# A change to a kernel

A Trainium2 kernel in raw Bass. Each change is traced through the code before it is run; then its result is given, and at the end why.

## The inputs

From the reference program:

~~~python
kernel_name = 'mk_gnn_ffn_d1_gnn_r8_b538a9'
_drawn_inputs = setup_inputs
def setup_inputs(seed: int=0):
    np.random.seed(seed)
    _w = jnp.asarray
    def _rec_inputs():
        import jax
        import jax.numpy as jnp
        _gk = jax.random.key(seed)
        x = -6.415e-05 + 1 * jax.random.normal(jax.random.fold_in(_gk, 1), (2500, 512), jnp.float32)
        src = jax.random.randint(jax.random.fold_in(_gk, 2), (80000,), 0, 2500, jnp.int32)
        dst = jax.random.randint(jax.random.fold_in(_gk, 3), (80000,), 0, 2500, jnp.int32)
        _o = jnp.argsort(dst, stable=True)
        src = src[_o]
        dst = dst[_o]
        return (x, src, dst)
    x, src, dst = _rec_inputs()
    def _L0_gnn_setup():
        import jax, jax.numpy as jnp
        import numpy as np
        N_NODES = 2500
        key = jax.random.key(seed)
        ks = jax.random.split(key, 6)
        d = 512
        E = 80000
        x = jax.random.normal(ks[0], (N_NODES, d), dtype=jnp.float32)
        edge_index = jax.random.randint(ks[1], (2, E), 0, N_NODES, dtype=jnp.int64)
        s = 1.0 / np.sqrt(d)
        W1 = jax.random.uniform(ks[2], (d, d), jnp.float32, -s, s)
        b1 = jax.random.uniform(ks[3], (d,), jnp.float32, -s, s)
        W2 = jax.random.uniform(ks[4], (d, d), jnp.float32, -s, s)
        b2 = jax.random.uniform(ks[5], (d,), jnp.float32, -s, s)
        return {'x': x, 'edge_index': edge_index, 'W1': W1, 'b1': b1, 'W2': W2, 'b2': b2}
    _L0_gnn_all = _L0_gnn_setup()
    _L0_gnn_in = {k: v for k, v in _L0_gnn_all.items() if k in ('W1', 'b1', 'W2', 'b2')}
    del _L0_gnn_all
    def _L0_ffn_setup():
        import jax, jax.numpy as jnp
        import numpy as np
        B, L, D, H, E, K = (8, 1024, 512, 256, 8, 2)
        SCALE = 0.02
        key = jax.random.key(seed)
        ks = jax.random.split(key, 6)
        return {'x': jax.random.normal(ks[0], (B, L, D), dtype=jnp.float32), 'Wg': jax.random.normal(ks[1], (D, E), dtype=jnp.float32) * SCALE, 'W1': jax.random.normal(ks[2], (E, D, H), dtype=jnp.float32) * SCALE, 'b1': jax.random.normal(ks[3], (E, H), dtype=jnp.float32) * SCALE, 'W2': jax.random.normal(ks[4], (E, H, D), dtype=jnp.float32) * SCALE, 'b2': jax.random.normal(ks[5], (E, D), dtype=jnp.float32) * SCALE}
    _L0_ffn_all = _L0_ffn_setup()
    _L0_ffn_in = {k: v for k, v in _L0_ffn_all.items() if k in ('Wg', 'W1', 'b1', 'W2', 'b2')}
    del _L0_ffn_all
    return {'x': x, 'src': src, 'dst': dst, 'L0_gnn_W1': _L0_gnn_in['W1'], 'L0_gnn_b1': _L0_gnn_in['b1'], 'L0_gnn_W2': _L0_gnn_in['W2'], 'L0_gnn_b2': _L0_gnn_in['b2'], 'L0_ffn_Wg': _L0_ffn_in['Wg'], 'L0_ffn_W1': _L0_ffn_in['W1'], 'L0_ffn_b1': _L0_ffn_in['b1'], 'L0_ffn_W2': _L0_ffn_in['W2'], 'L0_ffn_b2': _L0_ffn_in['b2']}
def setup_inputs(seed=0):
    import zlib
    import numpy as np
    out = dict(_drawn_inputs(seed))
    spreads = {}
    factors = {'L0_gnn_b1': 8.0, 'L0_gnn_b2': 3.601, 'L0_ffn_b1': 36.336, 'L0_ffn_b2': 6.562}
    for name, (base, spread) in spreads.items():
        noise = np.random.default_rng([zlib.crc32(name.encode()), seed]).standard_normal(out[name].shape)
        drawn = base * np.exp(spread * noise) if base else spread * noise
        out[name] = jnp.asarray(drawn.astype(out[name].dtype))
    for name, factor in factors.items():
        out[name] = (out[name] * factor).astype(out[name].dtype)
    return out
~~~

## The kernel

This version passes the check below. Parts that the changes do not touch are left out, as marked.

~~~python
from contextlib import ExitStack
import concourse.bass as bass
from concourse import mybir
F32 = mybir.dt.float32
F32R = mybir.dt.float32r
F16 = mybir.dt.float16
BF16 = mybir.dt.bfloat16
I32 = mybir.dt.int32
U32 = mybir.dt.uint32
ALU = mybir.AluOpType
ACT = mybir.ActivationFunctionType
AX = mybir.AxisListType
N, D, E = 2500, 512, 80000
P = 125
T = N // P
KC = D // 128
CH = 128
NCH = E // CH
CPP = NCH // P
W = 20
NW = N // W
MW = W * T
HW = W // 2
MH = MW // 2
KS = 4
SL = 2 * KS
FULL = 255
ROWS = 640
G = 5
GN = N // G
WG = NW // G
RING = 4
NE, H, HC = 8, 256, 2
B = 256
NB = (2 * N + NE * (B - 1)) // B
MOST = -(-N // B)
SPREAD = 8
NT = 2 * (NB + 1)
PAD = 512
SCALE = 32768.0
XB = 3
RAWS = 3
HALF = T // 4
BATCHES = ((0, 2), (2, 5), (5, 10), (10, 15), (15, 20))
ZF = 4
FLAWS_AT, ROWS_AT, FLAG_AT = 5, 7, 8
CUTS = (slice(0, 112), slice(112, P))
FAR = -1.0e4
EPS = 1e-5
ROUND = 12582912.0
EXPONENT = 255 << 23
LEAST, MOST_W = 2.0 ** -100, 2.0 ** 100
def gnn_moe(nc, x, src, dst, gW1, gb1, gW2, gb2, Wg, eW1, eb1, eW2, eb2, out):
    ctx = ExitStack()
    with ctx:
        def sem(name):
            return ctx.enter_context(nc.semaphore(name))
        def allocator(stack):
            return lambda name, shape, dt: stack.enter_context(nc.sbuf_tensor(name, shape, dt))
        edge_rows = nc.dram_tensor("edge_rows", [ROWS, 2 * CH], F32).ap()
        spans_d = nc.dram_tensor("spans_d", [2, NCH], F32).ap()
        xt_d = nc.dram_tensor("xt_d", [N, D], F32).ap()
        range_d = nc.dram_tensor("range_d", [1, 2 * NW + 1], I32).ap()
        counts_d = nc.dram_tensor("counts_d", [2, 128, T, N], BF16).ap()
# ... lines 65 to 77 left out
        sb = allocator(graph)
# ... lines 79 to 89 left out
        counts = sb("counts", [128, 2, T, GN], BF16)
        gather = ExitStack()
        slot_rows = allocator(gather)("slot_rows", [NW, SL, 2 * CH], F32)
        dst_next = allocator(gather)("dst_next", [P, 2, CPP * CH], I32)
        gather.close()
        closing = ExitStack()
        last_hi, last_lo = (allocator(closing)(n, [128, KC, GN], F32R) for n in ("last_hi", "last_lo"))
        closing.close()
        hot_key = sb("hot_key", [128, RING, SL, MH], F16)
        hot_lo = sb("hot_lo", [128, RING, SL, 128], F16)
        b1_col = sb("b1_col", [128, KC], F32)
        w1_scale = sb("w1_scale", [128, KC], F32)
        b2_row = sb("b2_row", [P, D], F32)
        key_w = sb("key_w", [128, NW, SL, 2], F16)
        lo_w = sb("lo_w", [128, NW, SL, 2], F16)
        iota_key = sb("iota_key", [128, MH], F16)
        iota_lo = sb("iota_lo", [128, 128], F16)
        win_base = sb("win_base", [128, 2, NW], F32)
        self_row = sb("self_row", [128, 255], F16)
        self_cols = sb("self_cols", [128, MW], F16)
        early = ExitStack()
        sb = allocator(early)
        x_in = sb("x_in", [P, 2 * HALF, D], F32)
        first_use = ExitStack()
        W1_size = allocator(first_use)("W1_size", [128, KC, D], F32)
        first_use.close()
        W2_raw = sb("W2_raw", [128, KC, D], F32)
        W1_sb = sb("W1_sb", [128, KC, D], F32)
        W1_most = sb("W1_most", [128, D], F32)
        w1_most = sb("w1_most", [128, KC], F32)
        w1_inverse = sb("w1_inverse", [128, KC], F32)
        xn = sb("xn", [P, 3, D], F32)
        xT = sb("xT", [128, 2, KC * P], F32)
        z = sb("z", [P, ZF, D], F32)
        stat1 = sb("stat1", [P, T, 6], F32)
        mv1 = sb("mv1", [P, T, 2], F32)
        std1 = sb("std1", [P, T], F32)
        rstd1 = sb("rstd1", [P, T], F32)
        shift1 = sb("shift1", [P, T], F32)
        dst_i = sb("dst_i", [P, CPP * CH], I32)
        src_i = sb("src_i", [P, CPP * CH], I32)
        edge_a = sb("edge_a", [P, CPP, CH], F32)
        edge_rows_sb = sb("edge_rows_sb", [P, CPP, 2, CH], F32)
        pad_rows = sb("pad_rows", [ROWS - NCH, 2 * CH], F32)
        spans = sb("spans", [P, 2, CPP], F32)
        spans_b = sb("spans_b", [NW, 2, NCH], F32)
        hit = sb("hit", [NW, 2, NCH], F32)
        chunk_up = sb("chunk_up", [NW, NCH], F32)
# ... lines 138 to 145 left out
        slot_i = sb("slot_i", [NW, 2, KS], I32)
        early.close()
        late = ExitStack()
        sb = allocator(late)
# ... lines 150 to 161 left out
        sb = allocator(ffn)
# ... lines 163 to 196 left out
        sb = allocator(route)
        before = sb("before", [P, P], F16)
# ... lines 199 to 218 left out
        ends_before = sb("ends_before", [1, NB, NE], F32)
        route.close()
        work = ExitStack()
        sb = allocator(work)
        xg = sb("xg", [128, XB, 2, D], F32)
        x_now = sb("x_now", [128, 2, D], F32)
        xT_hi, xT_lo = (sb(n, [128, KC, B], F32R) for n in ("xT_hi", "xT_lo"))
        b2_now = sb("b2_now", [128, 2, D], F32)
        parts = ExitStack()
        token_part = allocator(parts)("token_part", [P, 2 * T, 2, NT], F16)
        parts.close()
        he = sb("he", [128, HC, B], F32)
        he_hi, he_lo = (sb(n, [128, HC, B], F32R) for n in ("he_hi", "he_lo"))
        y = sb("y", [128, 2, 2, D], F32)
        work.close()
        ffn.close()
        psum = ctx.enter_context(nc.psum_tensor("psum", [128, 8, 512], F32))
        WIN, AGG, SM = 0, 2, 6
        TURNED = (WIN, WIN + 1, AGG + 2, AGG + 3)
        names = (
            "dst_in src_in next_blank next_in x_in_a x_in_b x_in_c x_in_d w1_in w2_in small_in tables spans_ready keys_ready "
            "spans_out spans_in rows_out idx_ready gathered rows_turned rows_used w1_size_ready w1_most_ready w1_turned w1_inverse_ready w1_spread w1_scaled "
            "stats_ready std_ready rstd_ready xn_ready xn_turned xn_T_ready z_done z_hi_ready z_ready z_lo_ready "
            "w2_hi_ready w_split flaws_ready flaws_done range_ready range_out range_in bounds_step bounds_ready bounds_out bounds_in "
            "gen_cleared gen_turned gen_taken gen_free gen_ready gen_win gen_half gen_split gen_stored gen_saved counts_in rest_in "
            "hot_ready win_done counts_ready counts_final agg_main agg_done relu_ready h1_hi_ready h1_split "
            "mlp2_done x2_ready std2_ready xt_ready res_in_a res_in_b res_in_c res_in_d res_sum x2_out_a x2_out_b x2_out_c x2_out_d xt_turned xt_T_ready gate_done "
            "gate_taken top_ready topi_ready dve_step act_step pool_step "
            "spare_out x2_landed route_tables chosen_ready ranked slots_known at_tile_ready parts_ready spread_ready spread_done tokens_ready "
            "shifted_ready exp_ready score_parts score_spread targets_ready "
            "ew_in_a ew_in_b ew_in_c w1_hi_ready w_hi_ready w_lo_ready eb_in b2_in_a b2_in_b xg_in_a xg_in_b xg_in_c x_now_ready turned xT_hi_ready xT_ready up_done "
            "gelu_ready he_ready down_done y0_taken y1_taken y_scaled waits_known rows_free y_out_a y_out_b").split()
        S = {n: sem(n) for n in names}
        block = ctx.enter_context(nc.Block())
        x_tiles = x.rearrange("(p t) d -> p t d", t=T)
        x_in_sems = [S["x_in_a"], S["x_in_b"], S["x_in_c"], S["x_in_d"]]
        res_in = [S["res_in_" + c] for c in "abcd"]
        x2_out = [S["x2_out_" + c] for c in "abcd"]
# ... lines 257 to 260 left out
        def stepper(eng, s):
            count = [0]
            def step(ins):
                ins.then_inc(s, 1)
                count[0] += 1
                eng.wait_ge(s, count[0])
            return step
        def counted(t):
            return WG * max(t - FLAG_AT, 0) // (T - 1 - FLAG_AT)
        def load_half(eng, n):
            for cut in CUTS:
                eng.dma_start(x_in[cut, HALF * (n % 2):HALF * (n % 2 + 1)], x_tiles[cut, HALF * n:HALF * (n + 1)]).then_inc(x_in_sems[n], 16)
        @block.sync
        def _(sp):
# ... lines 275 to 278 left out
            sp.wait_ge(S["spans_ready"], 1)
            sp.dma_start(spans_d.rearrange("a (p c) -> p a c", p=P), spans[:]).then_inc(S["spans_out"], 16)
            sp.wait_ge(S["tables"], 1)
            sp.dma_start(edge_rows[NCH:ROWS, :], pad_rows[:]).then_inc(S["rows_out"], 16)
            sp.wait_ge(S["keys_ready"], 1)
            for cut in CUTS:
                sp.dma_start(edge_rows[0:NCH, :].rearrange("(p c) e -> p (c e)", p=P)[cut],
                             edge_rows_sb[cut].rearrange("p c a e -> p (c a e)")).then_inc(S["rows_out"], 16)
            sp.wait_ge(S["spans_out"], 16)
            sp.dma_start(spans_b[:], spans_d.rearrange("(o a) c -> o a c", o=1).broadcast_to([NW, 2, NCH])).then_inc(S["spans_in"], 16)
            sp.wait_ge(S["next_blank"], 1)
            row = CPP * CH
            for n, ahead in enumerate((1, FULL)):
                sp.dma_start(dst_next[0:P - 1, n], dst[ahead:ahead + (P - 1) * row].rearrange("(p e) -> p e", e=row))\
                  .then_inc(S["next_in"], 16)
                sp.dma_start(dst_next[P - 1:P, n, 0:row - ahead], dst[ahead + (P - 1) * row:E].rearrange("(o e) -> o e", o=1))\
                  .then_inc(S["next_in"], 16)
            sp.wait_ge(S["xn_ready"], HALF)
            load_half(sp, 2)
            sp.wait_ge(S["range_ready"], 2)
# ... lines 299 to 316 left out
            def store(g, q):
                n = 4 * g + q
                rows = slice(n * P, (n + 1) * P)
                sp.wait_ge(S["xt_ready"], n + 1)
                for cut in CUTS:
                    sp.dma_start(out[rows, :][cut], x2[cut, q]).then_inc(x2_out[q], 16)
                    sp.dma_start(xt_d[rows, :][cut], xt[cut, q]).then_inc(x2_out[q], 16)
            def load_residual(g, q):
                for cut in CUTS:
                    sp.dma_start(x_res[cut, q], x[(4 * g + q) * P:(4 * g + q + 1) * P, :][cut]).then_inc(res_in[q], 16)
            def group_counts(n, g):
                return counts[:, g % 2], counts_d[n, :, :, g * GN:(g + 1) * GN]
            def load_expert(e):
                if e >= RAWS:
                    sp.wait_ge(S["w_hi_ready"], e - RAWS + 1)
                    sp.wait_ge(S["w_lo_ready"], e - RAWS + 1)
                sp.dma_start(w_raw[:, e % RAWS, 0].rearrange("p (k h) -> p k h", k=KC),
                             eW1[e].rearrange("(k p) h -> p k h", p=128)).then_inc(ew_in[e % RAWS], 16)
                sp.dma_start(w_raw[:, e % RAWS, 1].rearrange("p (k h) -> p k h", k=HC),
                             eW2[e].rearrange("(k p) h -> p k h", p=128)).then_inc(ew_in[e % RAWS], 16)
            sp.wait_ge(S["xn_ready"], 2 * HALF)
            load_half(sp, 3)
            sp.dma_start(out[N:N + PAD, :], x[0:PAD, :]).then_inc(S["spare_out"], 16)
            for it in range(G + 1):
# ... lines 341 to 353 left out
                if it < G:
                    sp.wait_ge(S["counts_ready"], WG * (it + 1))
                    with sp.If(flag > 0):
                        sp.dma_start(*group_counts(0, it)).then_inc(S["counts_in"], 16)
# ... lines 358 to 374 left out
            def load_bias(k):
                expert = sp.value_load(expert_i[0:1, k:k + 1], min_val=0, max_val=NE - 1)
                if k >= 2:
                    sp.wait_ge(S["y0_taken"], k)
                    sp.wait_ge(S["y1_taken"], k)
                sp.dma_start(b2_now[:, k % 2], eb2[bass.ds(expert, 1), :].broadcast_to([128, D])).then_inc(b2_in[k % 2], 16)
            def let_add(k):
                if k == 3:
                    sp.wait_ge(S["waits_known"], 1)
                if k >= 2:
                    sp.wait_ge(y_out[k % 2], 32 * (k // 2))
                if k in (1, 2):
                    sp.wait_ge(y_out[(k - 1) % 2], 32)
                elif k >= 3:
                    landed = sp.value_load(landed_i[0:1, k:k + 1], min_val=32, max_val=32 * NB)
                    sp.wait_ge(y_out[(k - 1) % 2], landed)
                sp.sem_inc(S["rows_free"], 1)
# ... lines 392 to 404 left out
        def _(pool):
# ... lines 406 to 434 left out
            def low_parts(a, b):
                for t in range(a, b):
                    pool.wait_ge(S["z_ready"], t + 1)
                    pool.wait_ge(S["z_hi_ready"], t + 1)
                    pool.tensor_tensor(z_lo[:, t], z[:, t % ZF], z_hi[:, t], ALU.subtract).then_inc(S["z_lo_ready"], 1)
            low_parts(0, 3)
            pool.wait_ge(S["idx_ready"], 1)
            pool.wait_ge(S["rows_out"], 48)
            for k in range(SL):
                pool.indirect_dma_start(out=slot_rows[:, k], out_offset=None, in_=edge_rows[:, :],
                                        in_offset=bass.IndirectOffsetOnAxis(ap=slot_i[:, k // KS, k % KS:k % KS + 1], axis=0),
                                        bounds_check=ROWS - 1).then_inc(S["gathered"], 16)
            low_parts(3, T)
            for k in range(KC):
# ... lines 449 to 451 left out
            def split_low(e):
                pool.wait_ge(S["w_hi_ready"], e + 1)
                pool.tensor_tensor(w1_lo[e][:], w_raw[:, e % RAWS, 0].rearrange("p (k h) -> p k h", k=KC), w1_hi[e][:].bitcast(F32), ALU.subtract)
                pool.tensor_tensor(w2_lo[e][:], w_raw[:, e % RAWS, 1].rearrange("p (k h) -> p k h", k=HC), w2_hi[e][:].bitcast(F32), ALU.subtract)\
                    .then_inc(S["w_lo_ready"], 1)
            pool.wait_ge(S["small_in"], 48)
            for g in range(G):
                for m in range(KC if g < G - 1 else 0):
                    pool.wait_ge(S["h1_hi_ready"], 4 * g + m + 1)
                    pool.tensor_tensor(h1_lo[:, m], h1[:, m], h1_hi[:, m].bitcast(F32), ALU.subtract).then_inc(S["h1_split"], 1)
                for q in range(4):
                    pool.wait_ge(res_in[q], 32 * (g + 1))
# ... lines 464 to 481 left out
            def gather(k):
                if k >= XB:
                    pool.wait_ge(S["x_now_ready"], k - XB + 1)
                for i in range(2):
                    pool.indirect_dma_start(out=xg[:, k % XB, i], out_offset=None, in_=xt_d[:, :],
                                            in_offset=bass.IndirectOffsetOnAxis(ap=token_i[:, 2 * k + i:2 * k + i + 1], axis=0)).then_inc(xg_in[k % XB], 16)
            def add_rows(k):
                pool.wait_ge(S["rows_free"], k + 1)
                for i in range(2):
                    pool.wait_ge(S["y_scaled"], 2 * k + i + 1)
                    pool.indirect_dma_start(out=out[:, :], in_=y[:, k % 2, i], in_offset=None,
                                            out_offset=bass.IndirectOffsetOnAxis(ap=target_i[:, 2 * k + i:2 * k + i + 1], axis=0),
                                            compute_op=ALU.add).then_inc(y_out[k % 2], 16)
# ... lines 495 to 505 left out
        def _(act):
            step = stepper(act, S["act_step"])
            act.dma_start(W1_sb[:], gW1.rearrange("(k p) n -> p k n", p=128)).then_inc(S["w1_in"], 16)
            for n in range(2):
                load_half(act, n)
# ... lines 511 to 513 left out
            act.wait_ge(S["w1_in"], 16)
            act.activation(W1_size[:], W1_sb[:], ACT.Abs).then_inc(S["w1_size_ready"], 1)
            act.wait_ge(S["tables"], 2)
            def roots(b):
                a, end = BATCHES[b]
                act.wait_ge(S["stats_ready"], b + 1)
                act.activation(std1[:, a:end], mv1[:, a:end, 1], ACT.Sqrt, bias=eps_t[0:P, 0:1]).then_inc(S["std_ready"], 1)
            def normal_rows(t):
                act.wait_ge(S["rstd_ready"], [t < end for _, end in BATCHES].index(True) + 1)
                if t >= 3:
                    act.wait_ge(S["xn_turned"], t - 2)
                act.activation(xn[:, t % 3], x_in[:, t % (2 * HALF)], ACT.Identity, scale=rstd1[:, t:t + 1], bias=shift1[:, t:t + 1])\
                   .then_inc(S["xn_ready"], 1)
            def normal_columns(t):
                act.wait_ge(S["xn_turned"], t + 1)
                if t >= 2:
                    act.wait_ge(S["z_done"], t - 1)
                act.activation(xT[:, t % 2], psum[:, SM + t % 2, 0:KC * P], ACT.Copy).then_inc(S["xn_T_ready"], 1)
            def split_z(t):
                act.wait_ge(S["z_done"], t + 1)
                act.activation(z_hi[:, t], psum[0:P, AGG + t % 2], ACT.Copy).then_inc(S["z_hi_ready"], 1)
                if t >= ZF:
                    act.wait_ge(S["z_lo_ready"], t - ZF + 1)
                act.activation(z[:, t % ZF], psum[0:P, AGG + t % 2], ACT.Copy).then_inc(S["z_ready"], 1)
            def take_counts(w):
                act.wait_ge(S["win_done"], w + 1)
                it, place = w // WG, W * (w % WG)
                if w % WG == 0 and it >= 2:
                    act.wait_ge(S["agg_done"], it - 1)
                act.activation(counts[:, it % 2, :, place:place + W], psum[:, WIN + w % 2, 0:MW].rearrange("p (w h) -> p h w", w=W),
                               ACT.Copy).then_inc(S["counts_ready"], 1)
            def std2(g, q):
                act.wait_ge(S["x2_ready"], 4 * g + q + 1)
                act.activation(ln2[:, q % 2, 8:9], ln2[:, q % 2, 7:8], ACT.Sqrt, bias=eps_t[0:P, 0:1]).then_inc(S["std2_ready"], 1)
            def gate_rows(g, q):
                n = 4 * g + q
                bank = WIN + q % 2 if g == G - 1 else SM if q == 2 else SM + 1
                act.wait_ge(S["xt_turned"], n + 1)
                if g >= 1:
                    act.wait_ge(S["gate_done"], n - 3)
                act.activation(gate_x[:, q], psum[:, bank, 0:KC * P], ACT.Copy).then_inc(S["xt_T_ready"], 1)
            def relu(g, m):
                if m == 0:
                    act.wait_ge(S["agg_done"], g + 1)
                    if g == 0:
                        act.wait_ge(S["w_split"], 1)
                    if g >= 1:
                        act.wait_ge(S["h1_split"], 4 * g)
                act.activation(h1[:, m], psum[:, AGG + m, 0:GN], ACT.Relu, bias=b1_col[:, m:m + 1], scale=w1_scale[:, m:m + 1])\
                   .then_inc(S["relu_ready"], 1)
            def relu_high(g, m):
                if g < G - 1 and g >= 1:
                    act.wait_ge(S["mlp2_done"], 4 * g)
                act.wait_ge(S["relu_ready"], 4 * g + m + 1)
                act.activation((last_hi if g == G - 1 else h1_hi)[:, m], h1[:, m], ACT.Copy).then_inc(S["h1_hi_ready"], 1)
            def split_high_up(e):
                act.wait_ge(ew_in[e % RAWS], 32 * (e // RAWS + 1))
                act.activation(w1_hi[e][:], w_raw[:, e % RAWS, 0].rearrange("p (k h) -> p k h", k=KC), ACT.Copy).then_inc(S["w1_hi_ready"], 1)
            def split_high_down(e):
                act.activation(w2_hi[e][:], w_raw[:, e % RAWS, 1].rearrange("p (k h) -> p k h", k=HC), ACT.Copy).then_inc(S["w_hi_ready"], 1)
            def split_high(e):
                split_high_up(e)
                split_high_down(e)
            roots(0)
            normal_rows(0)
            normal_rows(1)
            roots(1)
            normal_columns(0)
            for t in range(T):
                for b in (2, 3, 4):
                    if t + 4 == BATCHES[b][0]:
                        roots(b)
                if t + 2 < T:
                    normal_rows(t + 2)
                if t + 1 < T:
                    normal_columns(t + 1)
                split_z(t)
                for w in range(counted(t - 1), counted(t)):
                    take_counts(w)
            act.dma_start(W2_raw[:], gW2.rearrange("(k p) n -> p k n", p=128)).then_inc(S["w2_in"], 16)
            act.wait_ge(S["small_in"], 48)
            for it in range(1, G + 1):
                g = it - 2
                if 0 <= g:
                    for m in range(KC):
                        relu(g, m)
                    for m in range(KC):
                        relu_high(g, m)
                for j in range(WG):
                    if it < G:
                        take_counts(WG * it + j)
                    if it == 1 and 8 <= j < 8 + KC:
                        if j == 8:
                            act.wait_ge(S["w2_in"], 16)
                        act.activation(W2_hi[:, j - 8], W2_raw[:, j - 8], ACT.Copy).then_inc(S["w2_hi_ready"], 1)
                    for at, back, q in ((2, 1, 3), (6, 0, 0), (12, 0, 1), (17, 0, 2)):
                        if j == at and 0 <= g - back:
# ... lines 611 to 639 left out
            act.wait_ge(S["at_tile_ready"], 1)
            act.activation(token_part[:, :, 0], at_tile[:], ACT.Copy, scale=iota_p[:]).then_inc(S["parts_ready"], 1)
            def turned_high(k):
                for i in range(2):
                    act.wait_ge(S["turned"], 2 * k + i + 1)
                    act.activation(xT_hi[:, :, i * 128:(i + 1) * 128], psum[:, i].rearrange("p (c n) -> p c n", c=KC), ACT.Copy)\
                       .then_inc(S["xT_hi_ready"], 1)
            def take_block(k):
                act.wait_ge(xg_in[k % XB], 32 * (k // XB + 1))
                if k >= 1:
                    act.wait_ge(S["turned"], 2 * k)
                act.activation(x_now[:], xg[:, k % XB], ACT.Copy).then_inc(S["x_now_ready"], 1)
            take_block(0)
            turned_high(0)
# ... lines 654 to 678 left out
        def _(dve):
# ... lines 680 to 685 left out
            dve.tensor_reduce(spans[:, 1], dst_v, AX.X, ALU.max).then_inc(S["spans_ready"], 1)
            dve.wait_ge(S["w1_size_ready"], 1)
            step(dve.tensor_tensor(W1_most[:], W1_size[:, 0], W1_size[:, 1], ALU.max))
            step(dve.tensor_tensor(W1_most[:], W1_most[:], W1_size[:, 2], ALU.max))
            dve.tensor_tensor(W1_most[:], W1_most[:], W1_size[:, 3], ALU.max).then_inc(S["w1_most_ready"], 1)
            dve.wait_ge(S["src_in"], 32)
            step(dve.tensor_scalar(lo_part, src_v, 1.0 / T, 0.5 / T - 0.5, ALU.mult, ALU.add))
            step(dve.tensor_scalar(lo_part, lo_part, ROUND, ROUND, ALU.add, ALU.subtract))
            step(dve.scalar_tensor_tensor(edge_a[:], lo_part, -float(T), src_v, ALU.mult, ALU.add))
            dve.scalar_tensor_tensor(key_part, dst_v, float(T), edge_a[:], ALU.mult, ALU.add).then_inc(S["keys_ready"], 1)
            def statistics(b):
                a, end = BATCHES[b]
                for t in range(a, end):
                    dve.wait_ge(x_in_sems[t // HALF], 32)
                    ins = dve.bn_stats(stat1[:, t], x_in[:, t % (2 * HALF)])
                step(ins)
                for t in range(a, end):
                    ins = dve.bn_aggr(mv1[:, t], stat1[:, t])
                ins.then_inc(S["stats_ready"], 1)
            def scales(b):
                a, end = BATCHES[b]
                dve.wait_ge(S["std_ready"], b + 1)
                step(dve.reciprocal(rstd1[:, a:end], std1[:, a:end]))
                dve.scalar_tensor_tensor(shift1[:, a:end], mv1[:, a:end, 0], -1.0, rstd1[:, a:end], ALU.mult, ALU.mult)\
                   .then_inc(S["rstd_ready"], 1)
            def weight_scale():
                dve.wait_ge(S["w1_turned"], 1)
                step(dve.tensor_reduce(w1_most[:], psum[:, WIN].rearrange("p (m k) -> p m k", m=KC), AX.X, ALU.max))
                step(dve.tensor_scalar(w1_most[:], w1_most[:], LEAST, MOST_W, ALU.max, ALU.min))
                step(dve.tensor_scalar(w1_scale[:].bitcast(I32), w1_most[:].bitcast(I32), EXPONENT, None, ALU.bitwise_and))
                dve.tensor_scalar(w1_inverse[:].bitcast(I32), w1_scale[:].bitcast(I32), -1, 254 << 23, ALU.mult, ALU.add)\
                   .then_inc(S["w1_inverse_ready"], 1)
            def scale_weights():
                dve.wait_ge(S["w1_spread"], 1)
                for k in range(KC):
                    ins = dve.tensor_tensor(W1_sb[:, k], W1_sb[:, k], psum[:, WIN + 1], ALU.mult)
                ins.then_inc(S["w1_scaled"], 1)
            def find_windows():
                dve.wait_ge(S["tables"], 1)
                dve.wait_ge(S["spans_in"], 16)
                for a in range(2):
                    step(dve.tensor_scalar(hit[:, a], spans_b[:, 1], win_lo[:, a:a + 1], None, ALU.is_lt, ALU.add,
                                           accum_out=first[:, a:a + 1]))
                for a in range(2):
                    ins = dve.tensor_scalar(slot_i[:, a], slot_iota[:], first[:, a:a + 1], None, ALU.add)
                ins.then_inc(S["idx_ready"], 1)
                for a in range(2):
                    step(dve.tensor_scalar(hit[:, a], spans_b[:, 0], win_hi[:, a:a + 1], None, ALU.is_le, ALU.add,
                                           accum_out=last[:, a:a + 1]))
                step(dve.scalar_tensor_tensor(flaw[:, 0:2], first[:], float(KS), last[:], ALU.add, ALU.is_lt))
                dve.wait_ge(S["next_in"], 64)
                for n, op in enumerate((ALU.is_gt, ALU.is_equal)):
                    step(dve.tensor_tensor(edge_a[:].rearrange("p c e -> p (c e)"), dst_i[:], dst_next[:, n], op))
                    step(dve.tensor_reduce(flaw[:, n + 2:n + 3], edge_a[:], AX.XY, ALU.max))
                step(dve.tensor_reduce(flaw[:, 4:5], flaw[:, 0:4], AX.X, ALU.add))
                dve.tensor_copy(flaw[:, 0:1], flaw[:, 4:5]).then_inc(S["flaws_ready"], 1)
            def take_rows(k):
                at = 256 * (k % 2)
                keys = psum[:, TURNED[k // 2], at:at + NW].rearrange("p (w o) -> p w o", o=1)
                lows = psum[:, TURNED[k // 2], at + 128:at + 128 + NW].rearrange("p (w o) -> p w o", o=1)
                base = win_base[:, k // KS].rearrange("p (w o) -> p w o", o=1)
                dve.tensor_tensor(key_w[:, :, k], keys.broadcast_to([128, NW, 2]), base.broadcast_to([128, NW, 2]), ALU.subtract)
                dve.tensor_copy(lo_w[:, :, k], lows.broadcast_to([128, NW, 2])).then_inc(S["rows_used"], 1)
            statistics(0)
            weight_scale()
            scales(0)
            scale_weights()
            statistics(1)
            scales(1)
            statistics(2)
            scales(2)
            find_windows()
            statistics(3)
            dve.wait_ge(S["flaws_done"], 1)
            dve.tensor_scalar(flag_i[:], psum[0:1, WIN, 510:511], 1.0, None, ALU.min).then_inc(S["range_ready"], 2)
            scales(3)
            dve.wait_ge(S["tables"], 2)
            dve.wait_ge(S["rows_turned"], SL)
            for k in range(SL):
                take_rows(k)
            dve.wait_ge(S["rows_used"], SL)
            dve.wait_ge(S["range_in"], 16)
            flag = dve.value_load(range_row[0:1, 2 * NW:], min_val=0, max_val=1)
            with dve.If(flag > 0):
                bounds = stepper(dve, S["bounds_step"])
                bounds(dve.tensor_scalar(hit[:, 0], spans_b[:, 0], win_hi[:, 1:2], None, ALU.is_le))
                bounds(dve.scalar_tensor_tensor(hit[:, 0], spans_b[:, 1], win_lo[:, 0:1], hit[:, 0], ALU.is_ge, ALU.mult))
                for n, places in enumerate((chunk_down, chunk_up)):
                    bounds(dve.tensor_tensor(hit[:, 1], hit[:, 0], places[:], ALU.mult))
                    bounds(dve.tensor_reduce(whole[:, n:n + 1], hit[:, 1], AX.X, ALU.max))
                bounds(dve.tensor_scalar(whole[:, 0:1], whole[:, 0:1], -1.0, float(NCH), ALU.mult, ALU.add))
                bounds(dve.tensor_copy(span_i[:, 0:1], whole[:, 0:1]))
                dve.scalar_tensor_tensor(span_i[:, 1:2], whole[:, 0:1], 1.0, whole[:, 1:2], ALU.add, ALU.max)\
# ... lines 779 to 783 left out
                dve.wait_ge(S["gen_turned"], 1)
                for n, (table, j) in enumerate((table, j) for table in (key_all, lo_all) for j in range(CPP)):
                    place = table[:, 0:NCH].rearrange("p (c j) -> p j c", j=CPP)[:, j]
                    dve.tensor_copy(place, psum[:, TURNED[1 + n // 4], 128 * (n % 4):128 * (n % 4) + P]).then_inc(S["gen_taken"], 1)
# ... lines 788 to 790 left out
                with dve.Fori(0, NW) as w:
# ... lines 792 to 805 left out
                    dve.wait_ge(S["gen_half"], w + 1)
                    dve.tensor_tensor(gen_counts[:, 1], window_sum, gen_counts[:, 0], ALU.subtract).then_inc(S["gen_split"], 1)
                dve.wait_ge(S["gen_stored"], NW + 1)
            def one_hots(w):
                if w >= RING:
                    dve.wait_ge(S["win_done"], w - RING + 1)
                for hot, iota, value, width in ((hot_key, iota_key, key_w, MH), (hot_lo, iota_lo, lo_w, 128)):
                    shape = [128, SL, width // 2, 2]
                    ins = dve.tensor_tensor(hot[:, w % RING].rearrange("p s (n two) -> p s n two", two=2),
                                            iota[:].rearrange("p (o n two) -> p o n two", o=1, two=2).broadcast_to(shape),
                                            value[:, w].rearrange("p s (o two) -> p s o two", o=1).broadcast_to(shape),
                                            ALU.is_equal)
                ins.then_inc(S["hot_ready"], 1)
            def residual(g, q):
                n = 4 * g + q
                bank = AGG + q if g == G - 1 else SM + q % 2
                dve.wait_ge(S["mlp2_done"], n + 1)
                dve.wait_ge(S["res_sum"], n + 1)
                if g >= 1:
                    dve.wait_ge(x2_out[q], 64 * g)
                step(dve.tensor_tensor(x2[:, q], psum[0:P, bank, :], x_res[:, q], ALU.add))
                step(dve.bn_stats(ln2[:, q % 2, 0:6], x2[:, q]))
                dve.bn_aggr(ln2[:, q % 2, 6:8], ln2[:, q % 2, 0:6]).then_inc(S["x2_ready"], 1)
            def residual_end(g, q):
                n = 4 * g + q
                dve.wait_ge(S["std2_ready"], n + 1)
                if g >= 1:
                    dve.wait_ge(S["xt_turned"], n - 3)
                step(dve.reciprocal(ln2[:, q % 2, 9:10], ln2[:, q % 2, 8:9]))
                dve.tensor_scalar(xt[:, q], x2[:, q], ln2[:, q % 2, 6:7], ln2[:, q % 2, 9:10],
                                  ALU.subtract, ALU.mult).then_inc(S["xt_ready"], 1)
            def gate_take(g, q):
                n = 4 * g + q
                bank = WIN + q % 2 if g == G - 1 else SM if q == 2 else SM + 1
                dve.wait_ge(S["gate_done"], n + 1)
                dve.tensor_copy(logits[:, n], psum[0:P, bank, 0:NE]).then_inc(S["gate_taken"], 1)
                dve.wait_ge(S["gate_taken"], n + 1)
                dve.max(top[:, n], logits[:, n]).then_inc(S["top_ready"], 1)
                dve.wait_ge(S["top_ready"], n + 1)
                dve.max_index(topi[:, n], top[:, n], logits[:, n]).then_inc(S["topi_ready"], 1)
            for w in range(WG):
                one_hots(w)
                if w == 5:
                    statistics(4)
                    scales(4)
            for it in range(1, G + 1):
                g = it - 2
                for j in range(WG):
                    if it < G:
                        one_hots(WG * it + j)
                    for at, back, q in ((1, 1, 1), (3, 1, 2), (10, 1, 3), (22, 0, 0)):
                        if j == at and 0 <= g - back:
                            gate_take(g - back, q)
                    for at, back, q in ((4, 1, 3), (8, 0, 0), (14, 0, 1), (19, 0, 2)):
                        if j == at and 0 <= g - back:
                            residual(g - back, q)
                        if j == at + 1 and 0 <= g - back:
                            residual_end(g - back, q)
            gate_take(G - 2, 1)
            gate_take(G - 2, 2)
            for m in range(KC):
                dve.wait_ge(S["h1_hi_ready"], 4 * (G - 1) + m + 1)
                dve.tensor_tensor(last_lo[:, m], h1[:, m], last_hi[:, m].bitcast(F32), ALU.subtract).then_inc(S["h1_split"], 1)
            residual(G - 2, 3)
            residual_end(G - 2, 3)
# ... lines 871 to 878 left out
            def split_low_up(e):
                dve.wait_ge(S["w1_hi_ready"], e + 1)
                dve.tensor_tensor(w1_lo[e][:], w_raw[:, e % RAWS, 0].rearrange("p (k h) -> p k h", k=KC), w1_hi[e][:].bitcast(F32), ALU.subtract)
            def split_low_down(e):
                dve.wait_ge(S["w_hi_ready"], e + 1)
                if e == RAWS:
                    dve.wait_ge(S["w_lo_ready"], RAWS)
                dve.tensor_tensor(w2_lo[e][:], w_raw[:, e % RAWS, 1].rearrange("p (k h) -> p k h", k=HC), w2_hi[e][:].bitcast(F32), ALU.subtract)\
                   .then_inc(S["w_lo_ready"], 1)
# ... lines 888 to 919 left out
            def twice(ap):
                return ap.rearrange("p (n o) -> p n o", o=1).broadcast_to([P, 2 * T, 2])
            def pairs(ap):
                return ap.rearrange("p n (s two) -> p n s two", two=2)
            def row_pairs(ap, rows):
                return ap.rearrange("p (o s two) -> p o s two", o=1, two=2).broadcast_to([P, rows, ap.shape[-1] // 2, 2])
            def pair_over(ap, rows, width):
                return ap.rearrange("p n (o two) -> p n o two", o=1).broadcast_to([P, rows, width // 2, 2])
# ... lines 928 to 948 left out
            step(dve.scalar_tensor_tensor(token_f[:], psum[:, 2, NT:2 * NT], float(P), token_low[:], ALU.mult, ALU.add))
            dve.tensor_scalar(token_i[:], token_f[:], 1.0, 0.0, ALU.subtract, ALU.max).then_inc(S["tokens_ready"], 1)
            dve.wait_ge(S["exp_ready"], 1)
            step(dve.tensor_reduce(total[:], shifted[:], AX.X, ALU.add))
# ... lines 953 to 970 left out
            def turned_low(k):
                for i in range(2):
                    dve.wait_ge(S["xT_hi_ready"], 2 * k + i + 1)
                    part = slice(i * 128, (i + 1) * 128)
                    dve.tensor_tensor(xT_lo[:, :, part], psum[:, i].rearrange("p (c n) -> p c n", c=KC),
                                      xT_hi[:, :, part].bitcast(F32), ALU.subtract).then_inc(S["xT_ready"], 1)
            split_low_down(3)
            split_low_up(4)
# ... lines 979 to 986 left out
            for k in range(NB):
                for m in range(HC):
                    dve.wait_ge(S["gelu_ready"], HC * k + m + 1)
                    if k >= 1:
                        dve.wait_ge(S["down_done"], 2 * k)
                    dve.tensor_tensor(he_lo[:, m], he[:, m], he_hi[:, m].bitcast(F32), ALU.subtract).then_inc(S["he_ready"], 1)
                turned_low(k + 1)
                if 1 <= k < 7:
                    (split_low_down, split_low_up)[k % 2](5 + (k - 1) // 2)
                dve.wait_ge(b2_in[k % 2], 16 * (k // 2 + 1))
                if k >= 2:
                    dve.wait_ge(y_out[k % 2], 32 * (k // 2))
                for i, taken in enumerate((S["y0_taken"], S["y1_taken"])):
                    dve.wait_ge(S["down_done"], 2 * k + i + 1)
                    dve.tensor_tensor(y[:, k % 2, i], psum[:, 4 + i], b2_now[:, k % 2], ALU.add).then_inc(taken, 1)
        @block.tensor
        def _(pe):
            mm = pe.matmul
            pe.wait_ge(S["tables"], 2)
            pe.wait_ge(S["w1_most_ready"], 1)
            for m in range(KC):
                ins = pe.transpose(psum[:, WIN, m * 128:(m + 1) * 128], W1_most[:, m * 128:(m + 1) * 128], ident[:])
            ins.then_inc(S["w1_turned"], 1)
            pe.wait_ge(S["w1_inverse_ready"], 1)
            for m in range(KC):
                ins = pe.transpose(psum[:, WIN + 1, m * 128:(m + 1) * 128], w1_inverse[:, m:m + 1].broadcast_to([128, 128]), ident[:])
            ins.then_inc(S["w1_spread"], 1)
            def turn_normal(t):
                pe.wait_ge(S["xn_ready"], t + 1)
                if t >= 2:
                    pe.wait_ge(S["xn_T_ready"], t - 1)
                for c in range(KC):
                    ins = pe.transpose(psum[:, SM + t % 2, c * P:(c + 1) * P], xn[:, t % 3, c * 128:(c + 1) * 128], ident[0:P, 0:P])
                ins.then_inc(S["xn_turned"], 1)
            def first_layer(t):
                pe.wait_ge(S["xn_T_ready"], t + 1)
                if t == 0:
                    pe.wait_ge(S["w1_scaled"], 1)
                if t >= 2:
                    pe.wait_ge(S["z_ready"], t - 1)
                for k in range(KC):
                    ins = mm(psum[0:P, AGG + t % 2], xT[:, t % 2, k * P:(k + 1) * P], W1_sb[:, k], start=(k == 0), stop=(k == KC - 1))
                ins.then_inc(S["z_done"], 1)
            def flaw_sum():
                pe.wait_ge(S["flaws_ready"], 1)
                mm(psum[0:1, WIN, 510:511], flaw[:, 0:1], ones[:], start=True, stop=True).then_inc(S["flaws_done"], 1)
            def turn_rows():
                pe.wait_ge(S["gathered"], 16 * SL)
                pe.wait_ge(S["range_ready"], 1)
                for k in range(SL):
                    at = 256 * (k % 2)
                    pe.transpose(psum[:, TURNED[k // 2], at:at + NW], slot_rows[:, k, 0:CH], ident[0:NW, 0:NW])
                    pe.transpose(psum[:, TURNED[k // 2], at + 128:at + 128 + NW], slot_rows[:, k, CH:2 * CH], ident[0:NW, 0:NW])\
                      .then_inc(S["rows_turned"], 1)
            turn_normal(0)
            for t in range(FLAG_AT + 1):
                turn_normal(t + 1)
                first_layer(t)
# ... lines 1045 to 1050 left out
            with pe.If(flag > 0):
                pe.wait_ge(S["rows_used"], SL)
                for n, (v, j) in enumerate((v, j) for v in range(2) for j in range(CPP)):
                    ins = pe.transpose(psum[:, TURNED[1 + n // 4], 128 * (n % 4):128 * (n % 4) + P], edge_rows_sb[:, j, v], ident[0:P, 0:P])
# ... lines 1055 to 1060 left out
                with pe.Fori(0, NW) as w:
# ... lines 1062 to 1065 left out
                    with pe.Fori(start, end) as c:
                        n = pe.snap(visit, min_val=0, max_val=NW * NCH)
                        pe.wait_ge(S["gen_ready"], n + 1)
                        mm(bank, gen_lo[:], gen_key[:], start=False, stop=False).then_inc(S["gen_free"], 1)
                        pe.reg_add(visit, visit, 1)
                    mm(psum[0:127, WIN, 0:MW], self_row[:, 128:255], self_cols[:], start=False, stop=True)\
                      .then_inc(S["gen_win"], 1)
            def window(w):
                if w >= 2:
                    pe.wait_ge(S["counts_ready"], w - 1)
                pe.wait_ge(S["hot_ready"], w + 1)
                for k in range(SL):
                    a = k // KS
                    mm(psum[:, WIN + w % 2, a * MH:(a + 1) * MH], hot_lo[:, w % RING, k], hot_key[:, w % RING, k],
                       start=(k == 0), stop=False)
                mm(psum[:, WIN + w % 2, 0:MW:T + 1], self_row[:, 127 - w:255 - w], self_cols[:, 0:MW:T + 1],
                   start=False, stop=True).then_inc(S["win_done"], 1)
            def sums_tile(g, t):
                if t == 0:
                    pe.wait_ge(S["counts_final"], g + 1)
                    if g == 0:
                        pe.wait_ge(S["z_ready"], T)
                        pe.wait_ge(S["rows_used"], SL)
                if g == 0:
                    pe.wait_ge(S["z_lo_ready"], t + 1)
                for n, half in enumerate((z_hi, z_lo)):
                    for c in range(KC):
# ... lines 1093 to 1131 left out
            def gate_bank(g, q):
                return WIN + q % 2 if g == G - 1 else SM if q == 2 else SM + 1
# ... lines 1134 to 1146 left out
            def gate(g, q):
                n = 4 * g + q
                pe.wait_ge(S["xt_T_ready"], n + 1)
                for c in range(KC):
                    ins = mm(psum[0:P, gate_bank(g, q), 0:NE], gate_x[:, q, c * P:(c + 1) * P], Wg_sb[:, c],
                             start=(c == 0), stop=(c == KC - 1))
                ins.then_inc(S["gate_done"], 1)
# ... lines 1154 to 1192 left out
            mm(psum[0:P, 0, 0:T * NE], before[:], choices, start=True, stop=True)
            mm(psum[0:P, 1, 0:T * NE], ones16[:], choices, start=True, stop=True).then_inc(S["ranked"], 1)
            pe.wait_ge(S["parts_ready"], 2)
            for n in range(2 * T):
# ... lines 1197 to 1201 left out
            def turn(k):
                pe.wait_ge(S["x_now_ready"], k + 1)
                for i in range(2):
                    for c in range(KC):
                        ins = pe.transpose(psum[:, i, c * 128:(c + 1) * 128], x_now[:, i, c * 128:(c + 1) * 128], ident[:])
                    ins.then_inc(S["turned"], 1)
# ... lines 1208 to 1252 left out
_INS = ["x", "src", "dst", "L0_gnn_W1", "L0_gnn_b1", "L0_gnn_W2", "L0_gnn_b2",
        "L0_ffn_Wg", "L0_ffn_W1", "L0_ffn_b1", "L0_ffn_W2", "L0_ffn_b2"]
def kernel(**inputs):
# ... lines 1256 to 1260 left out
    for name in _INS:
        a = _np.ascontiguousarray(inputs[name])
        arrays[f"in_{name}"] = a
        args.append(nc.dram_tensor(f"in_{name}", a.shape, mybir.dt.from_np(a.dtype), kind="ExternalInput").ap())
    args.append(nc.dram_tensor("out_x", (N + PAD, D), F32, kind="ExternalOutput").ap())
# ... lines 1266 to 1269 left out
~~~

## The check

Each version is built for the chip and then run in the instruction-level simulator with its race detector on. The run must end, and the outputs must be finite and agree with the reference within bounds. A version can fail by a data race, a semaphore race, a deadlock, NaN or inf, wrong values, a read of memory that it has not written, or a refusal by the build. The simulator fills memory that was never written with NaN and refuses most reads of bytes that still belong to an earlier tile.

## Change 1, to the kernel above

~~~diff
--- before.py
+++ after.py
@@ -113,13 +113,19 @@
         first_use = ExitStack()
         W1_size = allocator(first_use)("W1_size", [128, KC, D], F32)
         first_use.close()
-        W2_raw = sb("W2_raw", [128, KC, D], F32)
-        W1_sb = sb("W1_sb", [128, KC, D], F32)
+        second_use = ExitStack()
+        W2_raw = allocator(second_use)("W2_raw", [128, KC, D], F32)
+        second_use.close()
+        W1_hi = sb("W1_hi", [128, KC, D], F32R)
+        in_place = ExitStack()
+        W1_sb = allocator(in_place)("W1_sb", [128, KC, D], F32)
+        in_place.close()
+        W1_lo = sb("W1_lo", [128, KC, D], F32R)
         W1_most = sb("W1_most", [128, D], F32)
         w1_most = sb("w1_most", [128, KC], F32)
         w1_inverse = sb("w1_inverse", [128, KC], F32)
         xn = sb("xn", [P, 3, D], F32)
-        xT = sb("xT", [128, 2, KC * P], F32)
+        xn_T_hi, xn_T_lo = (sb(n, [128, 2, KC * P], F32R) for n in ("xn_T_hi", "xn_T_lo"))
         z = sb("z", [P, ZF, D], F32)
         stat1 = sb("stat1", [P, T, 6], F32)
         mv1 = sb("mv1", [P, T, 2], F32)
@@ -237,8 +243,8 @@
         TURNED = (WIN, WIN + 1, AGG + 2, AGG + 3)
         names = (
             "dst_in src_in next_blank next_in x_in_a x_in_b x_in_c x_in_d w1_in w2_in small_in tables spans_ready keys_ready "
-            "spans_out spans_in rows_out idx_ready gathered rows_turned rows_used w1_size_ready w1_most_ready w1_turned w1_inverse_ready w1_spread w1_scaled "
-            "stats_ready std_ready rstd_ready xn_ready xn_turned xn_T_ready z_done z_hi_ready z_ready z_lo_ready "
+            "spans_out spans_in rows_out idx_ready gathered rows_turned rows_used w1_size_ready w1_most_ready w1_turned w1_inverse_ready w1_spread w1_scaled w1_split "
+            "stats_ready std_ready rstd_ready xn_ready xn_turned xn_T_hi_ready xn_T_ready W1_hi_ready z_done z_hi_ready z_ready z_lo_ready "
             "w2_hi_ready w_split flaws_ready flaws_done range_ready range_out range_in bounds_step bounds_ready bounds_out bounds_in "
             "gen_cleared gen_turned gen_taken gen_free gen_ready gen_win gen_half gen_split gen_stored gen_saved counts_in rest_in "
             "hot_ready win_done counts_ready counts_final agg_main agg_done relu_ready h1_hi_ready h1_split "
@@ -528,7 +534,7 @@
                 act.wait_ge(S["xn_turned"], t + 1)
                 if t >= 2:
                     act.wait_ge(S["z_done"], t - 1)
-                act.activation(xT[:, t % 2], psum[:, SM + t % 2, 0:KC * P], ACT.Copy).then_inc(S["xn_T_ready"], 1)
+                act.activation(xn_T_hi[:, t % 2], psum[:, SM + t % 2, 0:KC * P], ACT.Copy).then_inc(S["xn_T_hi_ready"], 1)
             def split_z(t):
                 act.wait_ge(S["z_done"], t + 1)
                 act.activation(z_hi[:, t], psum[0:P, AGG + t % 2], ACT.Copy).then_inc(S["z_hi_ready"], 1)
@@ -579,6 +585,9 @@
             normal_rows(1)
             roots(1)
             normal_columns(0)
+            for k in range(KC):
+                act.wait_ge(S["w1_scaled"], k + 1)
+                act.activation(W1_hi[:, k], W1_sb[:, k], ACT.Copy).then_inc(S["W1_hi_ready"], 1)
             for t in range(T):
                 for b in (2, 3, 4):
                     if t + 4 == BATCHES[b][0]:
@@ -718,8 +727,17 @@
             def scale_weights():
                 dve.wait_ge(S["w1_spread"], 1)
                 for k in range(KC):
-                    ins = dve.tensor_tensor(W1_sb[:, k], W1_sb[:, k], psum[:, WIN + 1], ALU.mult)
-                ins.then_inc(S["w1_scaled"], 1)
+                    dve.tensor_tensor(W1_sb[:, k], W1_sb[:, k], psum[:, WIN + 1], ALU.mult).then_inc(S["w1_scaled"], 1)
+                for k in range(KC):
+                    dve.wait_ge(S["W1_hi_ready"], k + 1)
+                    ins = dve.tensor_tensor(W1_lo[:, k], W1_sb[:, k], W1_hi[:, k].bitcast(F32), ALU.subtract)
+                ins.then_inc(S["w1_split"], 1)
+            def columns_low(t):
+                dve.wait_ge(S["xn_T_hi_ready"], t + 1)
+                if t >= 2:
+                    dve.wait_ge(S["z_done"], t - 1)
+                dve.tensor_tensor(xn_T_lo[:, t % 2], psum[:, SM + t % 2, 0:KC * P], xn_T_hi[:, t % 2].bitcast(F32), ALU.subtract)\
+                   .then_inc(S["xn_T_ready"], 1)
             def find_windows():
                 dve.wait_ge(S["tables"], 1)
                 dve.wait_ge(S["spans_in"], 16)
@@ -752,13 +770,21 @@
             scale_weights()
             statistics(1)
             scales(1)
+            columns_low(0)
+            columns_low(1)
             statistics(2)
             scales(2)
+            columns_low(2)
             find_windows()
+            for t in range(3, 6):
+                columns_low(t)
             statistics(3)
             dve.wait_ge(S["flaws_done"], 1)
             dve.tensor_scalar(flag_i[:], psum[0:1, WIN, 510:511], 1.0, None, ALU.min).then_inc(S["range_ready"], 2)
+            columns_low(6)
             scales(3)
+            for t in range(7, FLAG_AT + 1):
+                columns_low(t)
             dve.wait_ge(S["tables"], 2)
             dve.wait_ge(S["rows_turned"], SL)
             for k in range(SL):
@@ -843,11 +869,15 @@
                 dve.max(top[:, n], logits[:, n]).then_inc(S["top_ready"], 1)
                 dve.wait_ge(S["top_ready"], n + 1)
                 dve.max_index(topi[:, n], top[:, n], logits[:, n]).then_inc(S["topi_ready"], 1)
-            for w in range(WG):
-                one_hots(w)
-                if w == 5:
-                    statistics(4)
-                    scales(4)
+            one_hots(0)
+            one_hots(1)
+            for t in range(FLAG_AT + 1, T):
+                columns_low(t)
+                for w in range(2 + counted(t - 1), min(2 + counted(t), WG)):
+                    one_hots(w)
+                    if w == 5:
+                        statistics(4)
+                        scales(4)
             for it in range(1, G + 1):
                 g = it - 2
                 for j in range(WG):
@@ -1021,11 +1051,14 @@
             def first_layer(t):
                 pe.wait_ge(S["xn_T_ready"], t + 1)
                 if t == 0:
-                    pe.wait_ge(S["w1_scaled"], 1)
+                    pe.wait_ge(S["w1_split"], 1)
                 if t >= 2:
                     pe.wait_ge(S["z_ready"], t - 1)
+                trio = [(xn_T_hi, W1_hi[:]), (xn_T_hi, W1_lo[:]), (xn_T_lo, W1_hi[:])]
                 for k in range(KC):
-                    ins = mm(psum[0:P, AGG + t % 2], xT[:, t % 2, k * P:(k + 1) * P], W1_sb[:, k], start=(k == 0), stop=(k == KC - 1))
+                    for n, (x_, w_) in enumerate(trio):
+                        ins = mm(psum[0:P, AGG + t % 2], x_[:, t % 2, k * P:(k + 1) * P], w_[:, k], start=(k == 0 and n == 0),
+                                 stop=(k == KC - 1 and n == 2))
                 ins.then_inc(S["z_done"], 1)
             def flaw_sum():
                 pe.wait_ge(S["flaws_ready"], 1)
~~~

### Trace

1. The diff, hunk by hunk.
 - SBUF: `W2_raw` moves to a closed stack, so `W1_size`, `W2_raw` and `W1_hi` share one 8192-byte range. `W1_lo` shares the range of `W1_sb`. `xT` (4000 bytes per partition) becomes `xn_T_hi` and `xn_T_lo` (8000 together).
 - Semaphores: `w1_split`, `xn_T_hi_ready` and `W1_hi_ready` are new.
 - ACT: `normal_columns` writes `xn_T_hi` and increments `xn_T_hi_ready`. A loop of four copies `W1_sb` to `W1_hi` after `normal_columns(0)`.
 - DVE: `scale_weights` increments `w1_scaled` four times, then makes `W1_lo`. `columns_low(t)` reads PSUM bank 6 + t % 2. Calls are spread over the stream, and the first window loop is reordered.
 - PE: `first_layer` waits for `w1_split` and issues 12 matmuls instead of 4.

2. Shared bytes of `W1_hi`. Can ACT write it while DVE still reads `W1_size`? The third max increments `w1_most_ready`. PE waits for it and gives `w1_turned`, DVE gives `w1_inverse_ready`, PE gives `w1_spread`, and DVE gives `w1_scaled`. ACT waits for `w1_scaled` k + 1, so the reads are finished. At the far end, `act.dma_start(W2_raw[:]...)` follows `split_z(19)`, which waited for `z_done` 20, after the last matmul that reads `W1_hi`. Both ends are ordered.

3. Shared bytes of `W1_lo`. For k = 0, DVE writes `W1_lo[:, 0]` over `W1_sb[:, 0]`, which it also reads, element for element. ACT's read of `W1_sb[:, 0]` is over once `W1_hi_ready` is 1. DVE's own scaled value passes through `w1_scaled` 1 and `W1_hi_ready` 1, so the same-engine read after write has semaphores behind it. k = 3 has counts of 4 and 4. The data is ordered, provided these waits can be met.

4. Operands. `columns_low` has one PSUM input and one SBUF input, within the one-PSUM-input limit that the Trainium skill's PSUM page gives for VectorE. Both inputs start at partition 0. The outputs are 4-byte values in SBUF. Each matmul output is 512 fp32, one bank. All three products pair F32R with F32R, as the tensors are declared. The space growth is 4000 bytes in `early`; the total cannot be formed, because allocations are left out.

5. PSUM banks 6 and 7. For t = 0, ACT reads bank 6, then DVE waits for `xn_T_hi_ready` 1 and reads it. PE's `turn_normal(2)` waits for `xn_T_ready` 1, now given by DVE. For t = 1 the same holds on bank 7. ACT can only return to bank 6 after `xn_turned` 3, which needs DVE's read finished. No same-bank overlap appears. `xn_T_hi[:, 0]` is rewritten at t = 2 after `z_done` 1, which also covers DVE's read of it.

6. Does the new handshake between ACT and DVE fit the order of the two streams? The DVE stream begins:
 - `statistics(0)`: `stats_ready` becomes 1.
 - `weight_scale()`: needs `w1_turned` 1, from PE, which depends on `w1_most_ready`.
 - `scales(0)`: needs `std_ready` 1, gives `rstd_ready` 1.
 - `scale_weights()`: needs `w1_spread` 1, raises `w1_scaled` to 4, then `dve.wait_ge(S["W1_hi_ready"], k + 1)` with k = 0.
 - `statistics(1)`: only after `scale_weights` has been passed.

7. The ACT stream begins:
 - `roots(0)`: waits for `stats_ready` 1, met; gives `std_ready` 1.
 - `normal_rows(0)` and `normal_rows(1)`: the index of the batch is 0, so both wait for `rstd_ready` 1, met by `scales(0)`.
 - `roots(1)`: `act.wait_ge(S["stats_ready"], b + 1)` with b = 1 needs 2.
 - `normal_columns(0)`, and then the new loop with the first `W1_hi_ready` increment.

8. Who raises `stats_ready` to 2? `statistics(b)` keeps only the last `bn_aggr` as `ins` and increments once per batch. Batch 0, tiles 0 and 1, gives 1; batch 1, tiles 2 to 4, gives the second. No other printed line increments it. So ACT at `roots(1)` needs `statistics(1)`, which lies behind DVE's wait for `W1_hi_ready` 1. That increment lies behind ACT's `roots(1)`. Each queue is in order, as the Trainium skill's TensorE page says of ScalarE and VectorE, so neither can step over its wait.

9. Could another engine break the cycle? PE after `w1_spread` performs `turn_normal(0)` and `turn_normal(1)`, then `first_layer(0)` waits for `xn_T_ready` 1 and `w1_split` 1; it gives neither semaphore. Pool's printed work waits for `idx_ready` or z counts. SP waits for `xn_ready` 5, while ACT has given only 2. `W1_hi_ready` is incremented by ACT alone. In the old code `scale_weights` waited only for PE's `w1_spread`, so `roots(1)` being early was harmless; the added wait closes the ring.

10. The later places, briefly. `one_hots(0)` and `one_hots(1)` come first, then t = 9 to 19. With `WG` = 25, `counted(8)` = 0 and `counted(9)` = 25 // 11 = 2, so windows 2 and 3 follow tile 9. At t = 19 `counted` is 25 and the `min` caps the range at 25, so all 25 windows are issued. Window 5 with `statistics(4)` falls at t = 11, whose range is 2 + 4 to 2 + 6; `counted(10)` = 4 makes t = 10 cover windows 4 and 5, so it is t = 10 that holds it. ACT's `roots(4)` comes at loop t = 11, and `columns_low(10)` needs only `normal_columns(10)`, issued at loop t = 9. No second ring forms there.

11. Weighing. The data hand-offs and PSUM reuse are ordered. The ring of steps 6 to 9 is certain on every schedule and is met within the first five tiles, before any output could be compared. The growth of 4000 bytes is only an open possibility of a build refusal. The forecast is that DVE stops at `W1_hi_ready` 1 and ACT at `stats_ready` 2, so the run never ends.

Verdict before the run: it deadlocks (chance of passing: 3 in 100).

### Result

The version deadlocked.

~~~text
DeadlockException: Deadlock detected!
simulate(): machine quiescent with 28 timeline(s) still parked — deadlock:
  core 0 I-1132: parked on SemWait { wait: SyncWait { sync_type: semaphore, id: 138, ant_name: Some("z_ready"), wait_mode: sem_ge_imm, wait_value: Some(1), wait_reg: None }, receive_overhead_ns: 8 }
  core 0 I-1779: parked on SemWait { wait: SyncWait { sync_type: semaphore, id: 128, ant_name: Some("stats_ready"), wait_mode: sem_ge_imm, wait_value: Some(2), wait_reg: None }, receive_overhead_ns: 8 }
  core 0 I-3634: parked on SemWait { wait: SyncWait { sync_type: semaphore, id: 135, ant_name: Some("W1_hi_ready"), wait_mode: sem_ge_imm, wait_value: Some(1), wait_reg: None }, receive_overhead_ns: 7 }
[cut]
~~~

## Trying a fix

Steps 6 to 9 found this ring: ACT I-1779 waits for `stats_ready` 2, DVE I-3634 for `W1_hi_ready` 1; `z_ready` 1 is downstream, and the list is cut. The `W1_hi` copies must precede `roots(1)`; their inputs come from before `statistics(1)`.

~~~diff
--- before.py
+++ after.py
@@ -584,9 +584,9 @@
             normal_rows(0)
             normal_rows(1)
-            roots(1)
-            normal_columns(0)
             for k in range(KC):
                 act.wait_ge(S["w1_scaled"], k + 1)
                 act.activation(W1_hi[:, k], W1_sb[:, k], ACT.Copy).then_inc(S["W1_hi_ready"], 1)
+            roots(1)
+            normal_columns(0)
             for t in range(T):
                 for b in (2, 3, 4):
~~~

The copies now need only `w1_scaled`, which follows `scales(0)` and PE's `w1_spread`. DVE then passes to `statistics(1)` and `roots(1)` is met. Every `columns_low` call traced against ACT's and PE's printed loops finds its counts, with `flaws_done` likely after tile 5. The open risks are the 4000 bytes added to `early`, which also shift it against the `late` tiles, and the left-out PE lines; passing is the likelier outcome. Chance of passing: 85 in 100.

The patched version passed the check.

The run confirms that the reordered ACT stream ends with values within bounds on these inputs; the patched version was not run on a chip. The patch cures the fault and keeps the whole change. It gives up only `roots(1)` and `normal_columns(0)` ahead of the copies. "must precede `roots(1)`" is too strong: DVE's `W1_lo` loop could instead follow `statistics(1)`. The forecast guessed at left-out PE lines when it placed `flaws_done`. No other printed place needs mending.

## Why change 1 failed

The rule is that a wait is never met when its only increment is queued behind a wait in the same ring. It follows from the code's order and the strict FIFO of ScalarE and VectorE in the Trainium skill's "TensorE: Matmul & The Clock Gate". Before the change, `scale_weights` waited on nothing that ACT issues after `roots(1)`. A chip would hang too: "Debugging Trainium Hangs" lists unsatisfiable semaphore waits as a cause (not run).

The trace in hindsight. The verdict before the run was right. Step 8 decided it by placing the second `stats_ready` increment behind DVE's new wait; steps 6, 7 and 9 complete the ring.

Step 10 is false where it says "Window 5 with `statistics(4)` falls at t = 11"; the range it gives for t = 11 is right, but window 5 is not in it. `counted(9)` is 2 and `counted(10)` is 4, so t = 10 covers windows 4 and 5, and t = 11 covers 6 and 7. The same sentence ends on the right value.

Its "No second ring forms there" rests partly on left-out PE lines around the windows. The patched version keeps that order, so its pass settles that doubt for this check, and also the doubt over the 4000 bytes of growth.

To carry over. When a change adds a handshake between two engines in the middle of existing code, list each engine's waits in issue order and check that no increment the new wait needs stands behind a wait that can be met only by work queued behind the new wait, directly or through other engines.
